# A change to a kernel

A Trainium2 kernel in raw Bass. Each change is traced through the code before it is run; then its result is given, and at the end why.

## The inputs

From the reference program:

~~~python
kernel_name = 'mk_adj_preln_d1_adj_r2_d87f23'
_drawn_inputs = setup_inputs
def setup_inputs(seed: int=0):
    np.random.seed(seed)
    _w = jnp.asarray
    def _rec_inputs():
        import jax
        import jax.numpy as jnp
        _gk = jax.random.key(seed)
        x = -0.0002928 + 1 * jax.random.normal(jax.random.fold_in(_gk, 1), (4096, 512), jnp.float32)
        _a = jax.random.bernoulli(jax.random.fold_in(_gk, 2), 0.000976562, (4096, 4096))
        _a = jnp.logical_or(_a, jnp.swapaxes(_a, -1, -2))
        _a = jnp.logical_or(_a, jnp.eye(4096, dtype=bool))
        _af = _a.astype(jnp.float32)
        adj = _af
        return (x, adj)
    x, adj = _rec_inputs()
    def _L0_gnn_setup():
        import jax, jax.numpy as jnp
        import numpy as np
        import math
        SENT_DIM = 512
        N_SENT = 2048
        key = jax.random.key(seed)
        ks = jax.random.split(key, 8)
        D = SENT_DIM
        s = 1.0 / math.sqrt(D)
        return {'sent_embed': jax.random.normal(ks[0], (N_SENT, D), dtype=jnp.float32), 'adj_tensor': jax.random.randint(ks[1], (N_SENT, N_SENT), 0, 2).astype(jnp.float32), 'W_q': jax.random.uniform(ks[2], (D, D), jnp.float32, -s, s), 'b_q': jax.random.uniform(ks[3], (D,), jnp.float32, -s, s), 'W_k': jax.random.uniform(ks[4], (D, D), jnp.float32, -s, s), 'b_k': jax.random.uniform(ks[5], (D,), jnp.float32, -s, s), 'W_v': jax.random.uniform(ks[6], (D, D), jnp.float32, -s, s), 'b_v': jax.random.uniform(ks[7], (D,), jnp.float32, -s, s)}
    _L0_gnn_all = _L0_gnn_setup()
    _L0_gnn_in = {k: v for k, v in _L0_gnn_all.items() if k in ('W_q', 'b_q', 'W_k', 'b_k', 'W_v', 'b_v')}
    del _L0_gnn_all
    return {'x': x, 'adj': adj, 'L0_gnn_W_q': _L0_gnn_in['W_q'], 'L0_gnn_b_q': _L0_gnn_in['b_q'], 'L0_gnn_W_k': _L0_gnn_in['W_k'], 'L0_gnn_b_k': _L0_gnn_in['b_k'], 'L0_gnn_W_v': _L0_gnn_in['W_v'], 'L0_gnn_b_v': _L0_gnn_in['b_v']}
def setup_inputs(seed=0):
    import zlib
    import numpy as np
    out = dict(_drawn_inputs(seed))
    spreads = {}
    factors = {'L0_gnn_W_q': 5.579,
     'L0_gnn_b_q': 8.0,
     'L0_gnn_W_k': 5.623,
     'L0_gnn_b_k': 8.0,
     'L0_gnn_b_v': 3.31}
    for name, (base, spread) in spreads.items():
        noise = np.random.default_rng([zlib.crc32(name.encode()), seed]).standard_normal(out[name].shape)
        drawn = base * np.exp(spread * noise) if base else spread * noise
        out[name] = jnp.asarray(drawn.astype(out[name].dtype))
    for name, factor in factors.items():
        out[name] = (out[name] * factor).astype(out[name].dtype)
    return out
~~~

## The kernel

This version passes the check below. Parts that the changes do not touch are left out, as marked.

~~~python
from contextlib import ExitStack
import concourse.bass as bass
from concourse import mybir
F32 = mybir.dt.float32
F16 = mybir.dt.float16
I32 = mybir.dt.int32
ALU = mybir.AluOpType
ACT = mybir.ActivationFunctionType
AX_X = mybir.AxisListType.X
ABSMAX = bass.bass_isa.ReduceOp.absmax
LARGEST = bass.bass_isa.ReduceOp.max
TOTAL = bass.bass_isa.ReduceOp.add
P = 128
NODES = 4096
DIM = 512
KC = DIM // P
TILES = NODES // P
QW = 512
QH = QW // 2
QT = QW // P
BLOCKS = NODES // QW
PAIRS = TILES // 2
STEPS = BLOCKS * PAIRS
TURN = 12
QUAD = 4
QUADS = TILES // QUAD
LEAD = 19
# ... lines 28 to 32 left out
V_BUFS = 3
OPS = 7
A11, A12, A22, S1, S2, S3, S4, A21 = range(8)
# ... lines 36 to 47 left out
def adj_preln_attention(nc, x, adj_t, wq, bq, wk, bk, wv_t, bv, out, g_dram, v_dram, h_dram):
    ctx = ExitStack()
    with ctx:
# ... lines 51 to 54 left out
        def sem(name):
            return ctx.enter_context(nc.semaphore(name))
        slots = sb("slots", [P, SLOTS, 2, QW], F32)
        g_buf = sb("g_buf", [P, G_BUFS, 2, OPS, 2, P], F16)
        v_buf = sb("v_buf", [P, V_BUFS, 2, 2, DIM], F16)
# ... lines 60 to 62 left out
        p_buf = sb("p_buf", [P, 5, 2, QW], F16)
        o_rows = sb("o_rows", [P, QUAD, DIM], F32)
# ... lines 65 to 72 left out
        bv_all = sb("bv_all", [P, DIM], F32)
# ... lines 74 to 79 left out
        row_out = sb("row_out", [P, QT], F32)
        u_cols = sb("u_cols", [P, KC], F32)
# ... lines 82 to 98 left out
        root = sb("root", [P, TILES], F32)
        rstd = sb("rstd", [P, TILES], F32)
        shift = sb("shift", [P, TILES], F32)
        newton = sb("newton", [P, QUAD], F32)
        def in_slots(first, count):
            return slots[:, first:first + count, :, :].rearrange("p s t n -> p (s t n)")
        wv_raw = in_slots(6, 2).rearrange("p (k n) -> p k n", k=KC)
        wk_raw = in_slots(8, 2).rearrange("p (k n) -> p k n", k=KC)
        wq_raw = in_slots(10, 2).rearrange("p (k n) -> p k n", k=KC)
        wv_pair = in_slots(16, 2).bitcast(F16).rearrange("p (s k n) -> p s k n", s=2, k=KC)
# ... lines 109 to 114 stand in the diff
        adj_buf = [adj_own[0][:, :, :], adj_own[1][:, :, :],
                   spare[:, 0:2 * QW].rearrange("p (t n) -> p t n", t=2)]
        x_rows = spare[:, 2 * QW:4 * QW].rearrange("p (t n) -> p t n", t=2)
        x_tail = run_min
        p_hi = [p_buf[:, u, :, :] for u in range(3)]
        p_lo = [p_buf[:, 3 + u, :, :] for u in range(2)]
        x_quad = [o_rows[:, :, :],
                  p_buf[:, 0:4, :, :].rearrange("p a t n -> p (a t n)").bitcast(F32).rearrange("p (t n) -> p t n", t=QUAD)]
# ... lines 123 to 125 left out
        u_row = run_min[0:1, 0, :]
        bq_wide = row_acc[:, :].rearrange("p (k n) -> p k n", k=KC)
        a_bank = [pb(f"za{u}", [P, QW]) for u in range(2)]
        b_bank = pb("zb", [P, QW])
        d_bank = pb("zd", [P, QW])
# ... lines 131 to 137 stand in the diff
            return o_bank[3] if t == 1 or t == 3 else o_bank[0] if t == TILES - 1 else o_bank[2]
        wv_loaded = sem("wv_loaded")
# ... lines 140 to 143 left out
        x_first_loaded = [sem(f"x_first_loaded{t}") for t in range(QUAD)]
# ... lines 145 to 149 left out
        v_loaded = [sem(f"v_loaded{u}") for u in range(V_BUFS)]
        h_loaded = [sem(f"h_loaded{u}") for u in range(2)]
        g_stored = [sem(f"g_stored{u}") for u in range(G_OPEN)]
        v_stored = [sem(f"v_stored{u}") for u in range(V_BUFS)]
        h_stored = [sem(f"h_stored{u}") for u in range(3)]
        stored = [sem(f"stored{u}") for u in range(QUAD)]
        ident_zero = sem("ident_zero")
        ident_ready = sem("ident_ready")
# ... lines 158 to 165 left out
        u_row_ready = sem("u_row_ready")
        u_row_copied = sem("u_row_copied")
        m_ready = sem("m_ready")
        u_ready = sem("u_ready")
        u_copied = sem("u_copied")
# ... lines 171 to 189 left out
        h_lo_ready = sem("h_lo_ready")
# ... lines 191 to 196 left out
        g_copied = sem("g_copied")
        s_seq = sem("s_seq")
        g_hi_ready = sem("g_hi_ready")
        g_lo_ready = sem("g_lo_ready")
# ... lines 201 to 210 left out
        m2_copied = sem("m2_copied")
# ... lines 212 to 231 left out
        own_sums_ready = sem("own_sums_ready")
        row_sum_ready = sem("row_sum_ready")
# ... lines 234 to 239 stand in the diff
        def slot(i):
            return slots[:, i % SLOTS, :, :]
        def g_of(i):
            if i < HELD and i % G_OPEN == G_OPEN - 1:
                return g_last
            return g_buf[:, i % G_OPEN if i < HELD else (i - HELD) % G_BUFS, :, :, :, :]
# ... lines 246 to 263 left out
        def seen(i):
            return (PAIRS - 1) * (i // PAIRS) + i % PAIRS
# ... lines 266 to 277 stand in the diff
        PARTS = LATE + 2
        block = ctx.enter_context(nc.Block())
        @block.sync
        def _(sp):
            x_quads = x.rearrange("(g t p) d -> g p t d", t=QUAD, p=P)
            out_quads = out.rearrange("(g t p) d -> g p t d", t=QUAD, p=P)
            def load_x(q):
                if q >= 2:
                    sp.wait_ge(normed, QUAD * (q - 2) + QUAD)
                sp.dma_start(x_quad[q % 2], x_quads[q]).then_inc(x_loaded[q % 2], 16)
# ... lines 288 to 302 left out
            def load_v(n):
                if n < V_BUFS:
                    sp.wait_ge(v_stored[n], 16 * ((PAIRS - 1 - n) // V_BUFS + 1))
                else:
                    sp.wait_ge(o_done, QT * (n - V_BUFS) + QT)
                sp.dma_start(v_buf[:, n % V_BUFS, :, :, :], v_dram[keys_of(n)]).then_inc(v_loaded[n % V_BUFS], 16)
# ... lines 309 to 316 left out
            def load_x_rows(s, a):
                if a == 0 and s > 0:
                    sp.wait_ge(finished, QUAD * s)
                if a == 2:
                    sp.wait_ge(finished, QUAD * s + 2)
                sp.dma_start(x_rows, x_quads[s][:, a:a + 2, :]).then_inc(x_back, 16)
            def store_v(j):
                sp.wait_ge(v_lo_ready, 2 * j + 2)
                sp.dma_start(v_dram[j], v_buf[:, j % V_BUFS, :, :, :]).then_inc(v_stored[j % V_BUFS], 16)
            def store_g(p):
                sp.wait_ge(g_lo_ready, 4 * (p // 2) + 4)
                sp.dma_start(g_dram[p], g_of(p)).then_inc(g_stored[p % G_OPEN], 16)
            def store_h(q):
                sp.wait_ge(h_lo_ready, QUAD * q + QUAD)
                sp.dma_start(h_dram[q], quad_h(q)).then_inc(h_stored[(q - 1) % 3], 16)
            def store_out(s, a):
                sp.wait_ge(finished, QUAD * s + a + 2)
                sp.dma_start(out_quads[s][:, a:a + 2, :], o_rows[:, a:a + 2, :]).then_inc(stored[a // 2], 16)
            for j, b in enumerate((bq, bk)):
                sp.dma_start(b_cols[:, j, :], b.rearrange("(k p) -> p k", p=P),
# ... lines 337 to 346 stand in the diff
                         .rearrange("p o n -> p (o n)")).then_inc(bv_loaded, 16)
            load_x(2)
            load_adj(0)
            load_adj(1)
            for g in range(QUADS + 1):
                if 1 <= g < QUADS:
                    store_h(g)
                if g == QUADS - 1:
                    load_h(1)
                if 1 <= g < QUADS:
# ... lines 357 to 373 left out
            for n in range(-3, STEPS):
# ... lines 375 to 381 left out
                if j == 0 and s + 2 < BLOCKS:
# ... lines 383 to 389 left out
                    load_x_rows(s, 0)
                if s == BLOCKS - 1 and j == 9:
# ... lines 392 to 404 stand in the diff
            nc.gpsimd.memset(ident[:, :], 0.0).then_inc(ident_zero, 1)
            nc.gpsimd.memset(log_p[:, :], LOG_P_SCALE).then_inc(log_ready, 1)
            pool.wait_ge(ident_zero, 1)
            nc.gpsimd.affine_select(out=ident[:, :], in_=ident[:, :], compare_op=ALU.not_equal, fill=1.0,
                                    base=0, pattern=[[-1, P]], channel_multiplier=1
                                    ).then_inc(ident_ready, 1)
# ... lines 411 to 415 left out
            def sum_rows(s):
                pool.wait_ge(row_acc_ready, s + 1)
                pool.wait_ge(floor_ready, min(s + 2, BLOCKS))
# ... lines 419 to 430 left out
        def _(pe):
            def transpose_h(t):
                pe.wait_ge(normed, t + 1)
                if t >= 2:
                    pe.wait_ge(h_lo_ready, t - 1)
                if 2 <= t < QUAD + 2:
                    pe.wait_ge(h_kept, t - 1)
                for k in range(KC):
                    mm = pe.transpose(hT_bank[t % 2][:, k, :], normal[t % 2][:, k * P:(k + 1) * P], ident[:, :])
                mm.then_inc(hT_ready, 1)
            def project_v(t):
                pe.wait_ge(h_lo_ready, t + 1)
# ... lines 443 to 445 left out
                elif t == 0:
                    pe.wait_ge(u_copied, 1)
# ... lines 448 to 452 left out
                span = slice(t % QUAD * P, (t % QUAD + 1) * P)
                for k in range(KC):
                    for m, (a, b) in enumerate(HI_LO):
                        mm = pe.matmul(v_bank(t)[:, :], h[:, a, k, span], wv_pair[:, b, k, :],
                                       start=(k == 0 and m == 0), stop=(k == KC - 1 and m == 2))
                mm.then_inc(v_ready, 1)
            def project_g(q, i):
                pe.wait_ge(h_lo_ready, QUAD * q + QUAD)
# ... lines 461 to 472 stand in the diff
                return [[block_h(s)[:, b, 2 * half + j, cols * QH:(cols + 1) * QH] for j in range(2)] for b in range(2)]
            def of_t(s, k):
                return [[block_t(s)[:, b, k, j, :] for j in range(2)] for b in range(2)]
            def product(i, bank, op, right, fresh):
                for j in range(2):
                    for m, (a, b) in enumerate(HI_LO):
                        mm = pe.matmul(bank[:, 0:QH], g_of(i)[:, a, op, j, :], right[b][j],
                                       start=(fresh and j == 0 and m == 0), stop=(j == 1 and m == 2),
                                       skip_group_check=not fresh)
                return mm
            def scores(i, piece):
                s, j = i // PAIRS, i % PAIRS
                a = a_bank[i % 2]
                if piece == 0:
                    if s == 0:
                        pe.wait_ge(g_lo_ready, 4 * (i // 2) + 3 + i % 2)
# ... lines 489 to 496 left out
                    product(i, a, A11, of_h(s, 0, 0), True).then_inc(m1_ready, 1)
                    if i >= 1:
                        pe.wait_ge(m2_copied, i)
                    product(i, b_bank, A12, of_h(s, 1, 0), True).then_inc(zb_ready, 1)
                if piece == 1:
# ... lines 502 to 504 left out
                    product(i, a, S2, of_t(s, T2), False).then_inc(u2_ready, 1)
                    if i >= 1:
                        pe.wait_ge(d_copied, i)
                    product(i, d_bank, S3, of_t(s, T3), True).then_inc(zd_ready, 1)
                if piece == 2:
                    pe.wait_ge(u2_copied, i + 1)
                    product(i, a, S1, of_t(s, T1), False).then_inc(u4_ready, 1)
                    pe.wait_ge(m7_copied, i + 1)
                    product(i, d_bank, A22, of_t(s, T4), False).then_inc(zd_ready, 1)
                if piece == 3:
                    pe.wait_ge(u4_copied, i + 1)
                    product(i, a, S4, of_h(s, 1, 1), False).then_inc(c12_ready, 1)
            def weigh_v(n, t):
                s, j = n // PAIRS, n % PAIRS
                if t == 0:
                    pe.wait_ge(p_hi_ready, n + 1)
                    pe.wait_ge(p_lo_ready, n + 1)
                    pe.wait_ge(v_loaded[n % V_BUFS], 16 * (n // V_BUFS + 1))
# ... lines 523 to 533 stand in the diff
                    if d == 0:
                        pe.wait_ge(wq_loaded[e], 16)
                    mm = pe.matmul(m_bank[d][:, :], wk_raw[:, e, d * P:(d + 1) * P], wq_raw[:, e, :],
                                   start=(e == 0), stop=(e == KC - 1))
                mm.then_inc(m_ready, 1)
# ... lines 539 to 542 left out
            for e in range(KC):
                pe.wait_ge(wk_loaded[e], 16)
# ... lines 545 to 564 stand in the diff
                g, i = k // QUAD, k % QUAD
# ... lines 566 to 572 left out
                elif 1 <= g <= QUADS:
# ... lines 574 to 587 left out
            pe.wait_ge(v_lo_ready, TILES)
            pe.wait_ge(g_copied, KC * QUADS)
# ... lines 590 to 611 left out
        def _(act):
            def square_root(q):
                act.wait_ge(var_ready, q + 1)
                span = slice(q * QUAD, (q + 1) * QUAD)
                nc.scalar.activation(root[:, span], var_eps[:, span], ACT.Sqrt).then_inc(root_ready, 1)
# ... lines 617 to 623 left out
            def high_h(t):
# ... lines 625 to 629 left out
                nc.scalar.copy(quad_h(q)[:, 0, :, t % QUAD * P:(t % QUAD + 1) * P], hT_bank[t % 2][:, :, :]
                               ).then_inc(h_hi_ready, 1)
            def high_v(t):
                j = t // 2
                act.wait_ge(v_ready, t + 1)
                if j >= V_BUFS:
                    act.wait_ge(v_stored[j % V_BUFS], 16 * (j // V_BUFS))
                nc.scalar.copy(v_buf[:, j % V_BUFS, t % 2, 0, :], v_bank(t)[:, :]).then_inc(v_hi_ready, 1)
# ... lines 638 to 647 stand in the diff
                    pair = 2 * q + u
                    act.wait_ge(s_seq, 4 * (2 * q + j) + 4)
# ... lines 650 to 656 stand in the diff
                    act.wait_ge(v_ready, TILES)
# ... lines 658 to 662 left out
                stage = first_t_stage if s == 0 else o_rows
                nc.scalar.copy(block_t(s)[:, 0, k, :, :].rearrange("p j n -> p (j n)"), stage[:, k, :]
# ... lines 665 to 678 left out
            def copy_m2(i):
                act.wait_ge(zb_ready, i + 1)
                nc.scalar.activation(mm_tmp[:, 1, :], b_bank[:, 0:QH], ACT.Copy, scale=kappa[:, 0:1]
                                     ).then_inc(m2_copied, 1)
# ... lines 683 to 706 left out
            def exp(n):
                act.wait_ge(lowered, n + 1)
                nc.scalar.activation(slot(n), slot(n), ACT.Exp, bias=log_p[:, 0:1], scale=-UNIT
                                     ).then_inc(p_ready, 1)
            def high_p(n):
                act.wait_ge(p_ready, n + 1)
                if n >= 3:
                    act.wait_ge(o_done, QT * (n - 3) + QT)
                nc.scalar.copy(p_hi[n % 3], slot(n)).then_inc(p_hi_ready, 1)
            def copy_o(s, t):
                act.wait_ge(o_done, QT * (PAIRS * s + PAIRS - 1) + t + 1)
                if s > 0:
                    act.wait_ge(stored[t // 2], 16 * s)
                act.wait_ge(t_lo_ready, KC * min(s + 2, BLOCKS))
                nc.scalar.copy(o_rows[:, t, :], o_bank[t][:, :]).then_inc(o_copied, 1)
# ... lines 722 to 725 left out
            def high_m(k):
                act.wait_ge(scales_ready, 2)
                nc.scalar.activation(m_pair[:, 0, k, :], m_bank[k][:, :], ACT.Copy, scale=up[1][:, 0:1]
                                     ).then_inc(m_hi_ready, 1)
            def keep_h(t):
                act.wait_ge(h_lo_ready, t + 1)
# ... lines 732 to 757 stand in the diff
                g, i = k // QUAD, k % QUAD
# ... lines 759 to 785 left out
                if g + 1 < QUADS:
                    high_h(k + QUAD)
# ... lines 788 to 803 stand in the diff
                    nc.scalar.activation(exp_first[:, :], log_p[:, :], ACT.Exp)
# ... lines 805 to 818 left out
            copy_m1(LEAD)
            exp(0)
            copy_u4(LEAD - 1)
            copy_d(LEAD - 1)
            high_p(0)
            copy_m2(LEAD)
            copy_c12(LEAD - 1)
            copy_u2(LEAD)
            copy_m7(LEAD)
            exp(1)
# ... lines 829 to 836 stand in the diff
                more = n + LEAD < STEPS
                soon = n + 2 < STEPS
                final = j == PAIRS - 1 and s == BLOCKS - 2
                if n + LEAD - 1 < STEPS:
                    copy_c12(n + LEAD - 1)
                if j == 0 and s >= 1:
                    copy_o(s - 1, 3)
                if more:
                    copy_m1(n + LEAD)
# ... lines 846 to 852 stand in the diff
                    copy_o(s, 1)
# ... lines 854 to 860 stand in the diff
                        high_t(s + 2, 0)
# ... lines 862 to 865 left out
                        high_t(s + 2, 3)
# ... lines 867 to 873 stand in the diff
                    if not final:
# ... lines 875 to 878 left out
        def _(dve):
# ... lines 880 to 887 left out
            def magnitude(k):
                dve.wait_ge(mag_reduced, k + 1)
                link(v.tensor_reduce(top[k][:, :], mag_all[k][:, :], AX_X, ALU.max))
                link(v.tensor_scalar(top[k][:, :], top[k][:, :], TINY, None, ALU.max))
                link(v.tensor_scalar(up_inv[k][:, :].bitcast(I32), top[k][:, :].bitcast(I32), EXPONENT, None,
                                     ALU.bitwise_and))
                link(v.tensor_scalar(up_inv[k][:, :], up_inv[k][:, :], 1.0 / HEADROOM[k], None, ALU.mult))
                v.reciprocal(up[k][:, :], up_inv[k][:, :]).then_inc(scales_ready, 1)
                dve.wait_ge(scales_ready, k + 1)
            def row_stats(t):
                q = t // QUAD
                if q == 0:
                    dve.wait_ge(x_first_loaded[t], 16)
                elif t % QUAD == 0:
                    dve.wait_ge(x_loaded[q % 2], 16 * ((q + 1) // 2))
                    dve.wait_ge(aggregated, QUAD * q)
                v.bn_stats(stats[:, t % QUAD, :], x_quad[q % 2][:, t % QUAD, :]).then_inc(stats_ready, 1)
# ... lines 905 to 909 left out
            def quad_var(q):
                span = slice(q * QUAD, (q + 1) * QUAD)
                dve.wait_ge(aggregated, QUAD * q + QUAD)
                v.tensor_copy(mean[:, span], mean_var[:, :, 0])
                v.tensor_scalar(var_eps[:, span], mean_var[:, :, 1], EPS, None, ALU.add).then_inc(var_ready, 1)
            def quad_rstd(q):
                span = slice(q * QUAD, (q + 1) * QUAD)
                r = rstd[:, span]
                dve.wait_ge(root_ready, q + 1)
                v.reciprocal(r, root[:, span]).then_inc(newton_seq, 1)
                dve.wait_ge(newton_seq, 4 * q + 1)
                v.tensor_tensor(newton[:, :], r, r, ALU.mult).then_inc(newton_seq, 1)
                dve.wait_ge(newton_seq, 4 * q + 2)
                v.scalar_tensor_tensor(out=newton[:, :], in0=newton[:, :], scalar=-0.5, in1=var_eps[:, span],
                                       op0=ALU.mult, op1=ALU.mult).then_inc(newton_seq, 1)
                dve.wait_ge(newton_seq, 4 * q + 3)
                v.scalar_tensor_tensor(out=r, in0=newton[:, :], scalar=1.5, in1=r,
                                       op0=ALU.add, op1=ALU.mult).then_inc(newton_seq, 1)
                dve.wait_ge(newton_seq, 4 * q + 4)
                v.scalar_tensor_tensor(out=shift[:, span], in0=mean[:, span], scalar=-1.0, in1=r,
                                       op0=ALU.mult, op1=ALU.mult).then_inc(rstd_ready, 1)
            def row_dot(t):
                dve.wait_ge(normed, t + 1)
                dve.wait_ge(w_copied, 1)
                if t:
                    dve.wait_ge(dots_done, t)
                v.scalar_tensor_tensor(out=dot_waste[:, :], in0=normal[t % 2], scalar=0.0, in1=w_all,
                                       op0=ALU.max, op1=ALU.mult, accum_out=dots[:, t:t + 1]).then_inc(dots_done, 1)
            def key_terms(q):
                span = slice(q * QUAD, (q + 1) * QUAD)
# ... lines 940 to 943 left out
            def low_h(t):
                h = quad_h(t // QUAD)
                span = slice(t % QUAD * P, (t % QUAD + 1) * P)
                dve.wait_ge(h_hi_ready, t + 1)
                v.tensor_tensor(h[:, 1, :, span], hT_bank[t % 2][:, :, :], h[:, 0, :, span], ALU.subtract
                                ).then_inc(h_lo_ready, 1)
            def low_v(t):
                dst = v_buf[:, t // 2 % V_BUFS, t % 2, :, :]
# ... lines 952 to 974 stand in the diff
                b11, b12, b21, b22 = [h_keep[:, 2 * half:2 * half + 2, cols * QH:(cols + 1) * QH]
                                      for half in range(2) for cols in range(2)]
                if k == T1:
                    dve.wait_ge(h_kept, QUAD)
                    ins = v.tensor_tensor(stage[:, T1, :, :], b12, b11, ALU.subtract)
                if k == T3:
                    ins = v.tensor_tensor(stage[:, T3, :, :], b22, b12, ALU.subtract)
# ... lines 982 to 988 left out
            def combine_t(s, part):
                stage = o_rows[:, :, :].rearrange("p k (j n) -> p k j n", j=2)
                h, done = block_h(s), 8 * s - 4
                def whole(half, cols):
                    return [h[:, b, 2 * half:2 * half + 2, cols * QH:(cols + 1) * QH] for b in range(2)]
                if part == 0:
                    dve.wait_ge(h_loaded[s % 2], 16 * h_loads(s))
                    if s == 1:
                        dve.wait_ge(normed, TILES - QUAD)
                    if s >= 3:
                        dve.wait_ge(stored[0], 16 * (s - 2))
                    hi, lo = whole(0, 0)
                    v.tensor_tensor(stage[:, T1, :, :], hi, lo, ALU.add).then_inc(t_seq, 1)
                    hi, lo = whole(0, 1)
                    v.tensor_tensor(stage[:, T3, :, :], hi, lo, ALU.add).then_inc(t_seq, 1)
                if part == 1:
                    if s >= 3:
                        dve.wait_ge(stored[1], 16 * (s - 2))
                    dve.wait_ge(t_seq, done + 2)
# ... lines 1008 to 1010 left out
                    v.tensor_tensor(stage[:, T2, :, :], hi, lo, ALU.add).then_inc(t_seq, 1)
                if part == 2:
                    dve.wait_ge(t_seq, done + 4)
# ... lines 1014 to 1017 left out
                if part == 3:
                    hi, lo = whole(1, 0)
                    v.tensor_tensor(stage[:, T4, :, :], hi, lo, ALU.add).then_inc(t_seq, 1)
                    dve.wait_ge(t_seq, done + 7)
                    v.tensor_tensor(stage[:, T4, :, :], stage[:, T4, :, :], stage[:, T2, :, :], ALU.subtract
                                    ).then_inc(t_seq, 1)
            def low_t(s, k):
                stage = first_t_stage if s == 0 else o_rows
                t = block_t(s)[:, :, k, :, :].rearrange("p s j n -> p s (j n)")
                dve.wait_ge(t_hi_ready, KC * s + k + 1)
                v.tensor_tensor(t[:, 1, :], stage[:, k, :], t[:, 0, :], ALU.subtract).then_inc(t_lo_ready, 1)
            def add_c11(i):
                dve.wait_ge(m1_copied, i + 1)
                dve.wait_ge(m2_copied, i + 1)
# ... lines 1032 to 1051 left out
            def see_min(i):
                j = i % PAIRS
                dve.wait_ge(negated, i + 1)
                if j == 1:
                    if i >= PAIRS:
                        dve.wait_ge(half_min_ready, i // PAIRS)
                    v.tensor_tensor(run_min[:, :, :], slot(i - 1), slot(i), ALU.min).then_inc(min_seen, 1)
                elif j > 1:
                    dve.wait_ge(min_seen, seen(i - 1))
                    v.tensor_tensor(run_min[:, :, :], run_min[:, :, :], slot(i), ALU.min).then_inc(min_seen, 1)
# ... lines 1062 to 1091 left out
            def halve_acc(s):
# ... lines 1093 to 1095 left out
                v.tensor_tensor(row_acc[:, :], acc[:, 0, :], acc[:, 1, :], ALU.add).then_inc(row_acc_ready, 1)
            def row_gain(s):
# ... lines 1098 to 1102 left out
                v.tensor_reduce(row_sum[:, :], sums, AX_X, ALU.add).then_inc(row_sum_ready, 1)
# ... lines 1104 to 1108 left out
            def add_bias(s, t):
                dve.wait_ge(row_out_ready, s + 1)
                dve.wait_ge(bv_loaded, 16)
                if s < BLOCKS - 1:
                    dve.wait_ge(o_copied, QT * s + t + 1)
                else:
                    dve.wait_ge(o_done, QT * (STEPS - 1) + t + 1)
                    dve.wait_ge(stored[t // 2], 16 * s)
                v.scalar_tensor_tensor(out=o_rows[:, t, :], in0=o_rows[:, t, :] if s < BLOCKS - 1 else o_bank[t][:, :],
                                       scalar=row_out[:, t:t + 1], in1=bv_all[:, :],
                                       op0=ALU.mult, op1=ALU.add).then_inc(biased, 1)
            def add_x(s, a, b, rows):
                dve.wait_ge(biased, QUAD * s + b)
                part = o_rows[:, a:b, :]
                v.scalar_tensor_tensor(out=part, in0=part, scalar=0.0, in1=rows,
                                       op0=ALU.max, op1=ALU.add).then_inc(finished, b - a)
# ... lines 1125 to 1127 left out
            def low_m(k):
                dve.wait_ge(m_hi_ready, k + 1)
                v.scalar_tensor_tensor(out=m_pair[:, 1, k, :], in0=m_bank[k][:, :], scalar=up[1][:, 0:1],
                                       in1=m_pair[:, 0, k, :], op0=ALU.mult, op1=ALU.subtract
                                       ).then_inc(m_lo_ready, 1)
            def low_wv(k):
                dve.wait_ge(wv_hi_ready, k + 1)
                v.scalar_tensor_tensor(out=wv_pair[:, 1, k, :], in0=wv_raw[:, k, :], scalar=up[0][:, 0:1],
                                       in1=wv_pair[:, 0, k, :], op0=ALU.mult, op1=ALU.subtract
                                       ).then_inc(wv_lo_ready, 1)
# ... lines 1138 to 1142 left out
            v.tensor_tensor(bias_product[:, :], b_cols[:, 0, :], b_cols[:, 1, :], ALU.mult).then_inc(bias_product_ready, 1)
            dve.wait_ge(bias_product_ready, 1)
            v.tensor_reduce(bias_part[:, :], bias_product[:, :], AX_X, ALU.add).then_inc(bias_part_ready, 1)
            for t in range(QUAD):
                row_stats(t)
# ... lines 1148 to 1150 left out
            quad_rstd(0)
            row_dot(0)
# ... lines 1153 to 1176 stand in the diff
            link(v.tensor_scalar(mag[1][:, KC:KC + 1], mag[1][:, KC:KC + 1], 1.0 / DIM, None, ALU.mult))
            largest_m(0)
# ... lines 1179 to 1182 left out
            for k in range(PARTS):
                g, i = k // QUAD, k % QUAD
                whole, half = opening_pair(k - 2), opening_pair(k - 1)
# ... lines 1186 to 1192 stand in the diff
                if i == 2 and 1 <= g <= QUADS:
                    combine_g(g - 1, 0)
                if i == 0 and 2 <= g <= QUADS + 1:
# ... lines 1196 to 1200 left out
                if i == 2 and 1 <= g <= QUADS:
# ... lines 1202 to 1204 left out
                if g + 1 < QUADS:
# ... lines 1206 to 1208 left out
                elif half >= 0:
                    add_c11(half)
                if whole >= 0:
                    weigh(whole)
                if k == 0:
# ... lines 1214 to 1230 stand in the diff
                if k == 5:
                    combine_first_t(T2)
# ... lines 1233 to 1235 left out
                    low_t(0, 2 * (k - 6) + 1)
                if k == LATE + 1:
# ... lines 1238 to 1246 stand in the diff
                if i == 3 and g + 1 < QUADS:
                    key_terms(g + 1)
            late = PAIRS - 2
            add_c11(late)
            see_min(late - 1)
# ... lines 1252 to 1275 left out
            lower(1)
            weigh(PAIRS + 1)
# ... lines 1278 to 1290 stand in the diff
                i = n + LEAD
                more, scored = i < STEPS, i - 1 < STEPS
                if first:
# ... lines 1294 to 1307 left out
                if lowered_by(n - 1) < lowered_by(n) == STEPS - 1:
                    add_up(STEPS - 1)
                    halve_acc(s)
                if j == PAIRS - 2 and s + 1 < BLOCKS:
# ... lines 1312 to 1315 left out
                    add_c11(i)
                if s >= 1 and j in (1, 3):
# ... lines 1318 to 1324 stand in the diff
                if s >= 1 and j == 6:
                    dve.wait_ge(x_back, 16 * (2 * (s - 1) + 2))
                    add_x(s - 1, 2, 4, x_rows)
                if s + 2 < BLOCKS:
# ... lines 1329 to 1333 left out
                if first:
                    lower(n + 2)
# ... lines 1336 to 1348 stand in the diff
    import concourse.bacc as _bacc
    from concourse import mybir as _mybir
    from concourse.bass_utils import run_bass_kernel_spmd as _run
    laid = {name: _np.asarray(inputs[name]) for name in _INS}
    laid["adj"] = laid["adj"].reshape(BLOCKS, QW, PAIRS, 2, P).transpose(0, 2, 4, 3, 1)
# ... lines 1354 to 1367 left out
~~~

## The check

Each version is built for the chip and then run in the instruction-level simulator with its race detector on. The run must end, and the outputs must be finite and agree with the reference within bounds. A version can fail by a data race, a semaphore race, a deadlock, NaN or inf, wrong values, a read of memory that it has not written, or a refusal by the build. The simulator fills memory that was never written with NaN and refuses most reads of bytes that still belong to an earlier tile.

## Change 1, to the kernel above

~~~diff
--- before.py
+++ after.py
@@ -109,6 +109,8 @@
         m_pair = in_slots(18, 2).bitcast(F16).rearrange("p (s k n) -> p s k n", s=2, k=KC)
         g_stage = in_slots(14, 2).rearrange("p (o u n) -> p o u n", o=8, u=2)
         h_keep = in_slots(2, 2).rearrange("p (k n) -> p k n", k=KC)
+        g_stages = [g_stage, p_buf[:, 0:4, :, :].rearrange("p a t n -> p (a t n)").bitcast(F32)
+                    .rearrange("p (o u n) -> p o u n", o=8, u=2)]
         first_t_stage = in_slots(4, 2).rearrange("p (k n) -> p k n", k=KC)
         quad_third = in_slots(12, 2).bitcast(F16).rearrange("p (s k n) -> p s k n", s=2, k=KC)
         g_last = spare[:, :].bitcast(F16)[:, 0:2 * OPS * 2 * P].rearrange("p (s o j n) -> p s o j n", s=2, o=OPS, j=2)
@@ -131,7 +133,6 @@
         o_bank = [pb(f"o{t}", [P, DIM]) for t in range(QT)]
         m_bank = [a_bank[0], a_bank[1], b_bank, d_bank]
         hT_bank = [o_bank[u][:, :].rearrange("p (k n) -> p k n", k=KC) for u in range(2)]
-        gT_bank = o_bank[3]
         w_bank, u_bank = o_bank[3], o_bank[2][:, 0:KC]
         u_row_bank = d_bank[0:1, :]
         def v_bank(t):
@@ -234,6 +235,7 @@
         inv_ready = sem("inv_ready")
         row_out_ready = sem("row_out_ready")
         o_done = sem("o_done")
+        o_half_done = sem("o_half_done")
         o_copied = sem("o_copied")
         biased = sem("biased")
         finished = sem("finished")
@@ -266,12 +268,20 @@
         def lowered_by(n):
             j = n - (STEPS - PAIRS)
             return min(n + 2 + (j >= 6) + (j >= 10), STEPS - 1)
+        def seen_by(n):
+            return PAIRS + n if n < 4 else PAIRS + 5 if n == 4 else n + LEAD - 1
         def added(i):
             return (PAIRS - 1) * (i // PAIRS) + max(i % PAIRS, 1)
         def opening_pair(k):
             g, i = k // QUAD, k % QUAD
             pair = 2 * (g - 2) + i // 2
             return pair if i % 2 == 1 and 0 <= pair < PAIRS else -1
+        def late_quad(q):
+            return q >= QUADS - 2
+        def gT_bank(q, i):
+            return o_bank[1] if late_quad(q) and i % 2 == 1 else o_bank[3]
+        def stage_of(q, j):
+            return g_stages[j if late_quad(q) else 0]
         def v_tile(k):
             return k if k < TILES - 2 else TILES - 2 + k - LATE if k >= LATE else -1
         LATE = QUAD * (QUADS + 1)
@@ -337,10 +347,9 @@
                              allow_slow_non_contiguous=True).then_inc(bias_loaded, 16)
             for e in range(KC):
                 sp.dma_start(wk_raw[:, e, :], wk[e * P:(e + 1) * P, :]).then_inc(wk_loaded[e], 16)
+                sp.dma_start(x_quad[0][:, e, :], x_quads[0][:, e, :]).then_inc(x_first_loaded[e], 16)
             for e in range(KC):
                 sp.dma_start(wq_raw[:, e, :], wq[e * P:(e + 1) * P, :]).then_inc(wq_loaded[e], 16)
-            for t in range(QUAD):
-                sp.dma_start(x_quad[0][:, t, :], x_quads[0][:, t, :]).then_inc(x_first_loaded[t], 16)
             sp.dma_start(wv_raw, wv_t.rearrange("(k p) n -> p k n", p=P)).then_inc(wv_loaded, 16)
             load_x(1)
             sp.dma_start(bv_all[:, :], bv.rearrange("(o n) -> o n", o=1).partition_broadcast(P)
@@ -392,13 +401,17 @@
                     sp.wait_ge(half_min_ready, BLOCKS)
                     sp.dma_start(x_tail[:, :, :], x_quads[s][:, 2:4, :]).then_inc(x_tail_back, 16)
             last = BLOCKS - 1
-            for t in range(QT):
+            for t in range(QT - 1):
                 sp.wait_ge(finished, QUAD * last + t + 1)
                 sp.dma_start(out_quads[last][:, t, :], o_rows[:, t, :]).then_inc(stored[t], 16)
+            for c in range(2):
+                cols = slice(c * DIM // 2, (c + 1) * DIM // 2)
+                sp.wait_ge(finished, QUAD * last + QT + c)
+                sp.dma_start(out_quads[last][:, QT - 1, cols], o_rows[:, QT - 1, cols]).then_inc(stored[QT - 1], 16)
             sp.wait_ge(stored[0], 16 * BLOCKS)
             sp.wait_ge(stored[1], 16 * BLOCKS)
             sp.wait_ge(stored[2], 16)
-            sp.wait_ge(stored[3], 16)
+            sp.wait_ge(stored[3], 32)
         @block.gpsimd
         def _(pool):
             nc.gpsimd.memset(zeros[:, :], 0.0).then_inc(zeros_ready, 1)
@@ -461,12 +474,15 @@
                 pe.wait_ge(m_lo_ready, KC)
                 if q == 0 and i == 0:
                     pe.wait_ge(v_lo_ready, 4)
+                elif late_quad(q) and i > 0:
+                    pe.wait_ge(h_lo_ready, TILES)
+                    pe.wait_ge(g_copied, KC * q + i - 1)
                 else:
                     pe.wait_ge(g_copied, KC * q + i)
                 h, c = quad_h(q), CHUNK_ORDER[i]
                 for k in range(KC):
                     for m, (a, b) in enumerate(HI_LO):
-                        mm = pe.matmul(gT_bank[:, :], m_pair[:, a, k, c * P:(c + 1) * P], h[:, b, k, :],
+                        mm = pe.matmul(gT_bank(q, i)[:, :], m_pair[:, a, k, c * P:(c + 1) * P], h[:, b, k, :],
                                        start=(k == 0 and m == 0), stop=(k == KC - 1 and m == 2))
                 mm.then_inc(gT_ready, 1)
             def of_h(s, half, cols):
@@ -523,11 +539,18 @@
                 if j == 0 and s > 0:
                     pe.wait_ge(o_copied, QT * (s - 1) + t + 1)
                 span = slice(t * P, (t + 1) * P)
-                for kt in range(2):
-                    for m, (a, b) in enumerate(((p_hi[n % 3], 0), (p_hi[n % 3], 1), (p_lo[n % 2], 0))):
-                        mm = pe.matmul(o_bank[t][:, :], a[:, kt, span], v_buf[:, n % V_BUFS, kt, b, :],
-                                       start=(j == 0 and kt == 0 and m == 0),
-                                       stop=(j == PAIRS - 1 and kt == 1 and m == 2))
+                halves = ((0, DIM),)
+                if n == STEPS - 1 and t == QT - 1:
+                    halves = ((0, DIM // 2), (DIM // 2, DIM))
+                for c, d in halves:
+                    for kt in range(2):
+                        for m, (a, b) in enumerate(((p_hi[n % 3], 0), (p_hi[n % 3], 1), (p_lo[n % 2], 0))):
+                            mm = pe.matmul(o_bank[t][:, c:d], a[:, kt, span], v_buf[:, n % V_BUFS, kt, b, c:d],
+                                           start=(j == 0 and kt == 0 and m == 0),
+                                           stop=(j == PAIRS - 1 and kt == 1 and m == 2),
+                                           skip_group_check=len(halves) > 1)
+                    if d < DIM:
+                        mm.then_inc(o_half_done, 1)
                 mm.then_inc(o_done, 1)
             def product_m(d):
                 for e in range(KC):
@@ -545,20 +568,20 @@
                 mm = pe.matmul(w_bank[:, :], bq_wide[:, e, :], wk_raw[:, e, :], start=(e == 0), stop=(e == KC - 1))
             mm.then_inc(w_ready, 1)
             product_m(0)
+            pe.wait_ge(ident_ready, 1)
+            transpose_h(0)
+            transpose_h(1)
             for e in range(KC):
                 mm = pe.matmul(u_row_bank, b_cols[:, 1, e:e + 1], wq_raw[:, e, :],
                                start=(e == 0), stop=(e == KC - 1))
             mm.then_inc(u_row_ready, 1)
-            pe.wait_ge(ident_ready, 1)
-            transpose_h(0)
-            transpose_h(1)
+            transpose_h(2)
+            transpose_h(3)
             product_m(1)
             pe.wait_ge(u_row_copied, 1)
             for d in range(KC):
                 mm = pe.transpose(u_bank[:, d:d + 1], u_row[:, d * P:(d + 1) * P], ident[0:1, 0:1])
             mm.then_inc(u_ready, 1)
-            transpose_h(2)
-            transpose_h(3)
             product_m(2)
             product_m(3)
             for k in range(PARTS):
@@ -638,10 +661,14 @@
             def copy_g(q, i):
                 c = CHUNK_ORDER[i]
                 act.wait_ge(gT_ready, KC * q + i + 1)
-                act.wait_ge(g_lo_ready, 4 * q + 2 * (i // 2))
-                to = g_stage[:, A11:A21 + 1:A21 - A11, :, :] if i % 2 == 0 else g_stage[:, A12:A22 + 1, :, :]
+                if late_quad(q) and q == QUADS - 1:
+                    act.wait_ge(g_lo_ready, 4 * q + 2 * (i // 2) - 2)
+                elif not late_quad(q) or i // 2 == 0:
+                    act.wait_ge(g_lo_ready, 4 * q + 2 * (i // 2))
+                stage = stage_of(q, i // 2)
+                to = stage[:, A11:A21 + 1:A21 - A11, :, :] if i % 2 == 0 else stage[:, A12:A22 + 1, :, :]
                 nc.scalar.activation(to.rearrange("p t u n -> p u t n"),
-                                     gT_bank[:, :].rearrange("p (u t n) -> p u t n", u=2, t=2),
+                                     gT_bank(q, i)[:, :].rearrange("p (u t n) -> p u t n", u=2, t=2),
                                      ACT.Identity, bias=u_cols[:, c:c + 1], scale=1.0).then_inc(g_copied, 1)
             def high_g(q, j):
                 for u in range(2):
@@ -650,7 +677,7 @@
                     if j == 0 and pair >= G_OPEN:
                         act.wait_ge(c12_ready, pair - G_OPEN + 1)
                         act.wait_ge(g_stored[pair % G_OPEN], 16 * (pair // G_OPEN))
-                    nc.scalar.copy(g_of(pair)[:, 0, :, j, :], g_stage[:, 0:OPS, u, :]).then_inc(g_hi_ready, 1)
+                    nc.scalar.copy(g_of(pair)[:, 0, :, j, :], stage_of(q, j)[:, 0:OPS, u, :]).then_inc(g_hi_ready, 1)
             def high_t(s, k):
                 if s == 1:
                     act.wait_ge(gT_ready, KC * QUADS)
@@ -732,26 +759,26 @@
                 nc.scalar.copy(h_keep[:, :, t * P:(t + 1) * P], hT_bank[t % 2][:, :, :]).then_inc(h_kept, 1)
             act.wait_ge(zeros_ready, 1)
             nc.scalar.activation(root_first[:, :], zeros[:, 0:1], ACT.Sqrt)
+            square_root(0)
             act.wait_ge(w_ready, 1)
             nc.scalar.copy(w_all, w_bank[:, :]).then_inc(w_copied, 1)
-            square_root(0)
             normalise(0)
             normalise(1)
             high_h(0)
             high_h(1)
             normalise(2)
             normalise(3)
-            act.wait_ge(u_row_ready, 1)
-            nc.scalar.copy(u_row, u_row_bank).then_inc(u_row_copied, 1)
             keep_h(0)
             keep_h(1)
             high_h(2)
             high_h(3)
+            keep_h(2)
+            keep_h(3)
+            act.wait_ge(u_row_ready, 1)
+            nc.scalar.copy(u_row, u_row_bank).then_inc(u_row_copied, 1)
             act.wait_ge(wv_loaded, 16)
             for k in range(KC):
                 high_wv(k)
-            keep_h(2)
-            keep_h(3)
             square_root(1)
             normalise(4)
             for k in range(PARTS):
@@ -788,16 +815,14 @@
                 if k in (5, 6):
                     high_t(0, 2 * (k - 5))
                     high_t(0, 2 * (k - 5) + 1)
-                if k == 7:
-                    square_root(3)
                 if k + QUAD + 1 < TILES:
                     normalise(k + QUAD + 1)
-                if k in (1, 2):
-                    high_m(2 * k - 2)
-                    high_m(2 * k - 1)
+                if k in (2, 3):
+                    high_m(2 * k - 4)
+                    high_m(2 * k - 3)
                 if not between and 1 <= g <= QUADS:
                     copy_g(g - 1, i)
-                if i == 2 and g + 2 < QUADS and g != 1:
+                if i == 2 and g + 2 < QUADS:
                     square_root(g + 2)
                 if k == LATE - 3:
                     act.wait_ge(log_ready, 1)
@@ -829,8 +854,6 @@
             high_p(1)
             copy_u4(LEAD)
             copy_d(LEAD)
-            exp(2)
-            high_p(2)
             for n in range(1, STEPS):
                 s, j = n // PAIRS, n % PAIRS
                 first = j == PAIRS - 2 and s + 1 < BLOCKS
@@ -846,7 +869,9 @@
                     copy_m2(n + LEAD)
                 if final:
                     copy_o(s, 0)
-                if soon and not first:
+                if n == 1:
+                    exp(2)
+                elif soon and not first:
                     for m in range(lowered_by(n - 1) + 1, lowered_by(n) + 1):
                         exp(m)
                 if final:
@@ -854,7 +879,9 @@
                 if more:
                     copy_u2(n + LEAD)
                     copy_m7(n + LEAD)
-                if soon and not first:
+                if n == 1:
+                    high_p(2)
+                elif soon and not first:
                     high_p(n + 2)
                 if s + 2 < BLOCKS:
                     if j == 9:
@@ -867,7 +894,7 @@
                 if more:
                     copy_u4(n + LEAD)
                     copy_d(n + LEAD)
-                if first:
+                if first or n == 1:
                     exp(n + 2)
                     high_p(n + 2)
                 if j == PAIRS - 1 and 0 <= s < BLOCKS - 1:
@@ -952,23 +979,23 @@
                 dve.wait_ge(v_hi_ready, t + 1)
                 v.tensor_tensor(dst[:, 1, :], v_bank(t)[:, :], dst[:, 0, :], ALU.subtract).then_inc(v_lo_ready, 1)
             def combine_g(q, j):
-                done = 4 * (2 * q + j)
+                done, stage = 4 * (2 * q + j), stage_of(q, j)
                 dve.wait_ge(g_copied, KC * q + 2 * j + 2)
-                v.tensor_tensor(g_stage[:, S1, :, :], g_stage[:, A21, :, :], g_stage[:, A22, :, :], ALU.add
+                v.tensor_tensor(stage[:, S1, :, :], stage[:, A21, :, :], stage[:, A22, :, :], ALU.add
                                 ).then_inc(s_seq, 1)
-                v.tensor_tensor(g_stage[:, S3, :, :], g_stage[:, A11, :, :], g_stage[:, A21, :, :], ALU.subtract
+                v.tensor_tensor(stage[:, S3, :, :], stage[:, A11, :, :], stage[:, A21, :, :], ALU.subtract
                                 ).then_inc(s_seq, 1)
                 dve.wait_ge(s_seq, done + 1)
-                v.tensor_tensor(g_stage[:, S2, :, :], g_stage[:, S1, :, :], g_stage[:, A11, :, :], ALU.subtract
+                v.tensor_tensor(stage[:, S2, :, :], stage[:, S1, :, :], stage[:, A11, :, :], ALU.subtract
                                 ).then_inc(s_seq, 1)
                 dve.wait_ge(s_seq, done + 3)
-                v.tensor_tensor(g_stage[:, S4, :, :], g_stage[:, A12, :, :], g_stage[:, S2, :, :], ALU.subtract
+                v.tensor_tensor(stage[:, S4, :, :], stage[:, A12, :, :], stage[:, S2, :, :], ALU.subtract
                                 ).then_inc(s_seq, 1)
             def low_g(q, j):
                 for u in range(2):
                     g = g_of(2 * q + u)
                     dve.wait_ge(g_hi_ready, 4 * q + 2 * j + u + 1)
-                    v.tensor_tensor(g[:, 1, :, j, :], g_stage[:, 0:OPS, u, :], g[:, 0, :, j, :], ALU.subtract
+                    v.tensor_tensor(g[:, 1, :, j, :], stage_of(q, j)[:, 0:OPS, u, :], g[:, 0, :, j, :], ALU.subtract
                                     ).then_inc(g_lo_ready, 1)
             def combine_first_t(k):
                 stage = first_t_stage.rearrange("p k (j n) -> p k j n", j=2)
@@ -1153,24 +1180,24 @@
             row_dot(1)
             low_h(0)
             low_h(1)
+            row_dot(2)
+            row_dot(3)
             dve.wait_ge(wv_loaded, 16)
             for k in range(KC):
                 last = largest(mag[0][:, k:k + 1], wv_raw[:, k, :])
             last.then_inc(mag_ready, 1)
-            row_dot(2)
-            row_dot(3)
-            magnitude(0)
             low_h(2)
             low_h(3)
-            dve.wait_ge(u_ready, 1)
-            v.tensor_copy(u_cols[:, :], u_bank).then_inc(u_copied, 1)
-            for k in range(KC):
-                low_wv(k)
+            magnitude(0)
             for t in range(QUAD, 2 * QUAD):
                 row_stats(t)
             for t in range(QUAD, 2 * QUAD):
                 aggregate(t)
             quad_var(1)
+            for k in range(KC):
+                low_wv(k)
+            dve.wait_ge(u_ready, 1)
+            v.tensor_copy(u_cols[:, :], u_bank).then_inc(u_copied, 1)
             dve.wait_ge(u_copied, 1)
             link(largest(mag[1][:, KC:KC + 1], u_cols[:, :]))
             quad_rstd(1)
@@ -1186,7 +1213,7 @@
                 seen_pair = opening_pair(k - 3)
                 if whole >= 0:
                     add_c2(whole)
-                if i == 3 and g + 2 < QUADS and g != 1:
+                if i == 3 and g + 2 < QUADS:
                     quad_rstd(g + 2)
                 if k < QUAD:
                     low_v(k)
@@ -1214,17 +1241,15 @@
                     magnitude(1)
                     v.tensor_scalar(kappa[:, :], up_inv[1][:, :], SCALE / UNIT, None, ALU.mult).then_inc(kappa_ready, 1)
                     link(v.tensor_scalar(u_cols[:, :], u_cols[:, :], up[1][:, 0:1], None, ALU.mult))
-                if k == 7:
-                    quad_rstd(3)
                 if k + QUAD < TILES:
                     row_dot(k + QUAD)
                 if whole >= 0:
                     negate(whole)
                 if seen_pair >= 0:
                     see_min(seen_pair)
-                if k in (1, 2):
-                    low_m(2 * k - 2)
-                    low_m(2 * k - 1)
+                if k in (2, 3):
+                    low_m(2 * k - 4)
+                    low_m(2 * k - 3)
                 if k == 4:
                     combine_first_t(T1)
                     combine_first_t(T3)
@@ -1238,9 +1263,13 @@
                     low_v(v_tile(k))
                 if 29 <= k < 33:
                     combine_t(1, k - 29)
-                if (i == 1 and g != 1 or k == 6) and g + 2 < QUADS:
+                if g < 2 and i < 2:
+                    row_stats(QUAD * (g + 2) + 2 * i)
+                    row_stats(QUAD * (g + 2) + 2 * i + 1)
+                if g >= 2 and i == 1 and g + 2 < QUADS:
                     for t in range(QUAD):
                         row_stats(QUAD * (g + 2) + t)
+                if i == 1 and g + 2 < QUADS:
                     for t in range(QUAD):
                         aggregate(QUAD * (g + 2) + t)
                     quad_var(g + 2)
@@ -1278,13 +1307,11 @@
             add_c11(LEAD)
             negate(PAIRS + 1)
             low_p(1)
-            see_min(PAIRS + 1)
             add_c2(LEAD)
             lower(2)
             weigh(LEAD - 1)
             negate(LEAD - 1)
             add_up(1)
-            see_min(LEAD - 1)
             for n in range(1, STEPS):
                 s, j = n // PAIRS, n % PAIRS
                 first = j == PAIRS - 2 and s + 1 < BLOCKS
@@ -1318,7 +1345,8 @@
                     add_bias(s - 1, j - 1)
                     add_bias(s - 1, j)
                 if scored:
-                    see_min(i - 1)
+                    for m in range(seen_by(n - 1) + 1, seen_by(n) + 1):
+                        see_min(m)
                 if s >= 1 and j == 2:
                     dve.wait_ge(x_back, 16 * (2 * (s - 1) + 1))
                     add_x(s - 1, 0, 2, x_rows)
@@ -1336,13 +1364,25 @@
                 if more:
                     add_c2(i)
             last = BLOCKS - 1
-            for t in range(QT):
+            for t in range(QT - 1):
                 add_bias(last, t)
                 if t == 0:
                     dve.wait_ge(x_back, 16 * (2 * last + 1))
                 if t == 2:
                     dve.wait_ge(x_tail_back, 16)
                 add_x(last, t, t + 1, (x_rows if t < 2 else x_tail)[:, t % 2:t % 2 + 1, :])
+            t = QT - 1
+            for c in (0, DIM // 2):
+                if c == 0:
+                    dve.wait_ge(o_half_done, 1)
+                else:
+                    dve.wait_ge(o_done, QT * STEPS)
+                part, cols = o_rows[:, t, c:c + DIM // 2], slice(c, c + DIM // 2)
+                v.scalar_tensor_tensor(out=part, in0=o_bank[t][:, cols], scalar=row_out[:, t:t + 1],
+                                       in1=bv_all[:, cols], op0=ALU.mult, op1=ALU.add).then_inc(biased, 1)
+                dve.wait_ge(biased, QUAD * last + t + 1 + (c > 0))
+                v.scalar_tensor_tensor(out=part, in0=part, scalar=0.0, in1=x_tail[:, 1, cols],
+                                       op0=ALU.max, op1=ALU.add).then_inc(finished, 1)
 _INS = ["x", "adj", "L0_gnn_W_q", "L0_gnn_b_q", "L0_gnn_W_k", "L0_gnn_b_k", "L0_gnn_W_v", "L0_gnn_b_v"]
 def kernel(**inputs):
     import numpy as _np
~~~

### Trace

1. Hunks in order.
 - `g_stages` adds a second stage over `p_buf[:, 0:4]`.
 - `gT_bank` becomes a function over `o_bank[3]`/`o_bank[1]`; `o_half_done`, `seen_by`, `late_quad` and `stage_of` are new.
 - SP: `x_first_loaded` DMAs move up; the last output row tile is stored in two halves on `stored[3]`.
 - PE: `project_g` waits change, the last `weigh_v` splits by columns, and the opening transposes move.
 - ACT: `copy_g`, `high_g`, opening order, `high_m` at k 2 and 3, `square_root(3)`, and `exp(2)`/`exp(3)` move.
 - DVE: stages, opening order, `row_stats` timing, `low_m`, `see_min` schedule, and a split tail.

2. Second stage size and owner. 8 ops × 2 × 128 fp32 is 8192 bytes; `p_buf[:, 0:4]` is 4 × 2 × 512 fp16, also 8192. The same bytes are `x_quad[1]`. Could `copy_g(6, 2)` overwrite x of quad 7? It waits `gT_ready`, and `project_g(6, 2)` now waits `h_lo_ready >= TILES`. `low_h(31)` follows the transpose of tile 31, which waits `normed` 32. Statistics precede that normalisation. The x bytes are dead by then.

3. Same bytes as `p_hi[0]`, later. Could `high_p(0)` land while `low_g(7, 1)` still reads stage 1? `high_p(0)` needs `exp(0)`, hence `lowered` 1. `lower(0)` follows `low_g(7, 1)` in the DVE's strict FIFO. Score pair 15 also waits `g_lo_ready` 4·7+3+1 = 32. Ordered.

4. Stage reuse waits. For q = 6, j = 0 the wait is 24, covering `low_g(5, 1)`; j = 1 uses stage 1 for the first time. For q = 7, j = 0 it is 28−2 = 26, exactly `low_g(6, 0)` with u = 1; j = 1 gives 28, exactly `low_g(6, 1)`. Each `low_g` follows its `high_g`, so ACT's reads are covered too.

5. gT banks. For q = 6: i = 1 goes to `o_bank[1]`, which is `hT_bank[1]`; its last reader is `low_h(31)`, covered by `h_lo_ready` 32. i = 2 returns to `o_bank[3]` with `g_copied` 24+1, so i = 0 is copied; i = 3 waits 26, so i = 1 is copied. For q = 7, i = 0 waits 28 and i = 1 waits 28, so (6, 3) is out. Before weighing, PE waits `g_copied, KC * QUADS`. PE reaches k = 29 after transpose 31 at k = 27, so the stronger wait makes no cycle.

6. Opening order. Is there a cycle around `transpose_h(2)`? It wants `h_lo_ready` 1 and `h_kept` 1. ACT runs `normalise(2)`, `normalise(3)`, `keep_h(0)`, `keep_h(1)` before `high_h(2)`; DVE runs `low_h(0)` before `row_dot(2)`. PE issues the u row product earlier, needing only loaded weights and biases. ACT's u row copy then meets `u_row_ready`; PE waits `u_row_copied` before the u transposes and before `product_m(3)` rewrites `d_bank`. `low_wv` waits on ACT's `high_wv`, after `magnitude(0)`. `square_root(1)` needs `quad_var(1)`, now earlier than `low_wv`. No cycle appears.

7. Statistics for quads 2 and 3. k = 0 handles tiles 8 and 9, k = 1 tiles 10 and 11, then aggregates; k = 4 and 5 handle 12 to 15. `row_stats(12)` waits `x_loaded[1]` 32 and `aggregated` 12. `load_x(3)` needs `normed` 8, from `normalise(7)` at ACT k = 2. Its place on SP is left out. `square_root(3)` at k = 6 precedes `normalise(12)` at k = 7, and `quad_rstd(3)` at k = 7 meets it. `high_m`/`low_m` finish at k = 3, before `project_g(0, 0)` at k = 4.

8. `exp` and `see_min`. ACT at n = 1 now issues `exp(2)`, `high_p(2)`, `exp(3)`, `high_p(3)`; n = 2 continues with 4. None is lost or doubled. `low_p(2)` meets `high_p(2)` behind `copy_m7(20)`, the same relation as `low_p(1)` behind `copy_m7(19)`. `seen_by` gives 16, 17, 18, 19, 21, 23, 24 for n = 0 to 6, so 17 through 24 each occur once, in order; at n = 4 the latest is 21 and at n = 5 it is 23, both at most i−1. Slot 16 is overwritten by `exp(16)` only at n = 14.

9. Tail counts. `biased` gets three increments, then two: waits of QUAD·last+4 and +5 match. `finished` is awaited at +4 and +5, each after one more increment. `stored[3]` gets 2 × 16 and is awaited at 32. The omitted `stored[1]` wait was taken by the same engine at t = 2; `row_out_ready` and `bv_loaded` likewise. DMA of the first half and the DVE write of the second half are disjoint bytes.

10. Tail accumulation values. At n = STEPS−1, j = 15, so `start` is false for both halves; columns 0:256 and 256:512 each receive six matmuls adding onto set bits. The values are right if nothing collides.

11. Tail bank. The first half ends with `mm.then_inc(o_half_done, 1)`; PE proceeds at once to `o_bank[t][:, c:d]` with c = 256, with no wait in between. DVE waits `dve.wait_ge(o_half_done, 1)` and reads `o_bank[t][:, cols]` with cols 0:256. What keeps that read from the six remaining matmuls into 256:512? `o_done, QT * STEPS` is awaited only for c > 0. DVE's earlier waits reach only `o_done` for t = 2. `row_out_ready` comes from DVE itself and `x_tail_back` from SP's DMA; neither follows PE's second half. Nothing orders the pair.

12. `o_bank[3]` is [P, 512] fp32, 2 KiB, one bank on all four quadrants. The Trainium skill's PSUM page states that a TensorE write and a VectorE read in one bank and quadrant collide even at disjoint columns, with an error and wrong data, and that guarding must be by bank rather than address. Disjoint columns therefore do not save it. Elsewhere `product` uses only `bank[:, 0:QH]` and waits for each copy before rewriting, so the printed scores never open this overlap.

13. Weighing. Stage reuse over `p_buf` and the alternating gT bank hold, closed by `h_lo_ready` 32 and pair 15's wait. The one open pair is DVE's first-half read against PE's second-half writes in `o_bank[3]`. DVE may lag enough in time to miss it, and a detector that looks only at bytes would not see it; by the ordering alone it is a PSUM bank conflict. The forecast is a data race of that kind.

Verdict before the run: it fails with a data race (chance of passing: 36 in 100).

### Result

The version failed with a data race.

~~~text
PsumBankConflict: PSUM bank conflict (core 0): DVE READ(o3) and the earlier PE WRITE(o3) both use PSUM bank 7, partitions 0-31, and nothing orders them: the earlier instruction is PE instruction #9387 and engine DVE is only synchronized with PE instructions through #9381.
Prior Instruction I-12150 :  PE Matmult out=[dt.float32@o3_set+256:[[512, 128], [1, 256]]] in=[dt.float16@v_buf_set+3328:[[6144, 128], [1, 256]], dt.float16@p_buf_set+4992:[[5120, 128], [1, 128]]] start_tensor_calc=False stop_tensor_calc=True tile_size=(128, 128) tile_position=(0, 0)  update:S[o_done]++1
Current Instruction I-20395 : DVE TensorScalarPtr wait:S[o_half_done]>=1 out=[dt.float32@o_rows_set+1536:[[2048, 128], [1, 256]]] in=[dt.float32@o3_set:[[512, 128], [1, 256]], dt.float32@row_out_set+3:[[4, 128], [1, 1]], dt.float32@bv_all_set:[[512, 128], [1, 256]]] op0=AluOpType.mult reverse0=False op1=AluOpType.add reverse1=False apply_transpose=False is_tensor_scalar_addr=False is_scalar_tensor_tensor=True is_tensor_tensor_scan=False negate_second_output=False  update:S[biased]++1
~~~

## Trying a fix

Steps 11 and 12 found it: DVE's read of `o3`, released by `o_half_done`, meets PE #9387, with only #9381 ordered. The halves need separate banks. `b_bank` is free after `m2_copied` reaches STEPS, so it can hold the first half throughout the last block and preserve the overlap.

~~~diff
--- before.py
+++ after.py
@@ -541,14 +541,16 @@
                 span = slice(t * P, (t + 1) * P)
                 halves = ((0, DIM),)
-                if n == STEPS - 1 and t == QT - 1:
+                if s == BLOCKS - 1 and t == QT - 1:
                     halves = ((0, DIM // 2), (DIM // 2, DIM))
+                    pe.wait_ge(m2_copied, STEPS)
                 for c, d in halves:
+                    bank = b_bank if d < DIM else o_bank[t]
                     for kt in range(2):
                         for m, (a, b) in enumerate(((p_hi[n % 3], 0), (p_hi[n % 3], 1), (p_lo[n % 2], 0))):
-                            mm = pe.matmul(o_bank[t][:, c:d], a[:, kt, span], v_buf[:, n % V_BUFS, kt, b, c:d],
+                            mm = pe.matmul(bank[:, c:d], a[:, kt, span], v_buf[:, n % V_BUFS, kt, b, c:d],
                                            start=(j == 0 and kt == 0 and m == 0),
                                            stop=(j == PAIRS - 1 and kt == 1 and m == 2),
                                            skip_group_check=len(halves) > 1)
-                    if d < DIM:
+                    if d < DIM and n == STEPS - 1:
                         mm.then_inc(o_half_done, 1)
                 mm.then_inc(o_done, 1)
@@ -1379,5 +1381,6 @@
                     dve.wait_ge(o_done, QT * STEPS)
                 part, cols = o_rows[:, t, c:c + DIM // 2], slice(c, c + DIM // 2)
-                v.scalar_tensor_tensor(out=part, in0=o_bank[t][:, cols], scalar=row_out[:, t:t + 1],
+                v.scalar_tensor_tensor(out=part, in0=(b_bank if c == 0 else o_bank[t])[:, cols],
+                                       scalar=row_out[:, t:t + 1],
                                        in1=bv_all[:, cols], op0=ALU.mult, op1=ALU.add).then_inc(biased, 1)
                 dve.wait_ge(biased, QUAD * last + t + 1 + (c > 0))
~~~

In the last block the first half starts and ends in `b_bank`, the second in `o_bank[3]`, so the early read shares no bank with the remaining matmuls. The last scores are issued at n = 108 and weighing of that block starts at n = 112, so `m2_copied` 128 makes no cycle. Each half keeps its 96 matmuls, and `o_half_done` still rises once. An unprinted late user of `b_bank` is the main risk. Chance of passing: 90 in 100.

The patched version passed the check.

The run confirms that separate banks cure the conflict and nothing further fails; the patched version was not run on a chip. The overlap stays. The patch gives up full-width matmuls for the last row tile throughout the last block, and repeats the `m2_copied` wait at each of its 16 pairs, where the first would do. That the last scores are issued at n = 108 rests on PE's left-out loop lines.

## Why change 1 failed

The rule is the Trainium skill's PSUM page: a TensorE write and a VectorE read of one bank and quadrant collide even at disjoint columns. In the passing kernel, `add_bias(last, 3)` waited for `QT * (STEPS - 1) + t + 1` on `o_done`, so PE had finished the tile before the read.

On a chip. If the two overlapped in time, the error would be raised and the read would mostly return wrong data; neither version was run on one.

The trace in hindsight. The forecast of the trace was right. Steps 11 and 12 decided it and hold. In step 6, "earlier" holds only in the sense of before `transpose_h(2)`: the change itself moves the u row product later, behind `transpose_h(0)` and `transpose_h(1)`. Several closures rest on left-out lines: the place of `lower(0)` after `low_g(7, 1)` in step 3, transpose 31 "at k = 27" in step 5, the place of `load_x(3)` in step 7, the engine that raises `row_out_ready` in step 11 (no printed line increments it), and some of the copy waits in step 12. The pass of the patched version supports the steps on stage reuse, the opening order and `see_min`, since the repair leaves those lines alone; this holds for the simulator only.

To carry over. When a change releases a reader after part of a PSUM tile, check whether TensorE still writes that same bank and quadrant afterwards; disjoint columns do not separate the two engines, so keep the early part in another bank or quadrant, or order the read against those matmuls with a semaphore.
